# A change to a kernel

A Trainium2 kernel in Tile for eight cores. Each change is traced through the code before it is run; then its result is given, and at the end why.

## The inputs

From the reference program:

~~~python
kernel_name = 'mk_adaln_d1_jaxref_r8_d2fa8e'
~~~

The reference program's inputs, by name, type and shape, before any split over the cores:

~~~text
L0_attn_x: bfloat16 [2, 512, 256]
L0_attn_w_qkv: bfloat16 [256, 768]
L0_attn_w_o: bfloat16 [256, 256]
L0_attn_dw1: bfloat16 [256, 1, 4, 128]
L0_attn_qkw: bfloat16 [1, 4, 128, 4, 16]
L0_attn_dd_w: bfloat16 [256, 1, 64]
L0_ffn_router_w: bfloat16 [256, 8]
L0_ffn_gate_w: bfloat16 [8, 256, 256]
L0_ffn_up_w: bfloat16 [8, 256, 256]
L0_ffn_down_w: bfloat16 [8, 256, 256]
L0_ffn_shared_gate_w: bfloat16 [256, 256]
L0_ffn_shared_up_w: bfloat16 [256, 256]
L0_ffn_shared_down_w: bfloat16 [256, 256]
L0_c: bfloat16 [2, 256]
L0_wmod: bfloat16 [256, 1536]
~~~

## The kernel

This version passes the check below.

~~~python
import numpy as np
from concourse import mybir, bass
from concourse.libnrt import PhysicalAddress, get_dma_mask_from_physical, logical_to_physical_core_id
F32 = mybir.dt.float32
F16 = mybir.dt.float16
BF = mybir.dt.bfloat16
U32 = mybir.dt.uint32
ACTF = mybir.ActivationFunctionType
ALU = mybir.AluOpType
AX = mybir.AxisListType
POOL = mybir.EngineType.Pool
NODE = 128
def input_shard_spec():
    return {"L0_attn_x": ("core_a", ("core_b", "hbm"), None), "L0_c": ("core_a", None)}
def peers(arm):
    base = (arm.logical - arm.logical % 8) % NODE
    return arm.logical % 8, [
        logical_to_physical_core_id(base + r, arm.node_id_4, trn_type="TRN2") for r in range(8)
    ]
def send(src_phys, dst_phys, mask, src, dst, sem):
    legal = get_dma_mask_from_physical(src_phys, dst_phys)
    mask &= legal
    pa = PhysicalAddress.from_phys(dst_phys)
    return bass.RemoteDMATransfer(
        dma_engine_mask=mask, srcs=[src], dsts=[bass.Dst(dst, rid=pa.rid, pnc=pa.pnc, write_sem=sem)]
    )
def bc(ap, axis, n):
    u = ap.unsqueeze(axis)
    shape = list(u.shape)
    shape[axis] = n
    return u.to_broadcast(shape)
def kernel(tc, ins, outs):
    nc = tc.nc
    with (
        tc.sbuf_pool(name="sb", bufs=1) as sb,
        tc.sbuf_pool(name="wk", bufs=2) as wk,
        tc.sbuf_pool(name="wk4", bufs=4) as wk4,
        tc.psum_pool(name="ps", bufs=1) as ps,
    ):
        got = [
            sb.tile([128, 4, 512], F16, name="rq"),
            sb.tile([128, 4, 128], F16, name="rA"),
            sb.tile([128, 4, 128], F16, name="rB"),
            sb.tile([128, 4, 256], F16, name="ro"),
            sb.tile([128, 8, 256], BF, name="fin"),
            sb.tile([128, 4, 256], F16, name="rv"),
        ]
        zz = sb.tile([128, 512], F16, name="zz")
        ones = sb.tile([128, 128], F32, name="ones")
        nc.gpsimd.memset(ones[:], 1.0)
        nc.vector.memset(got[4][:, 0:5, :], 0.0)
        nc.gpsimd.memset(got[4][:, 5:8, :], 0.0)
        nc.vector.memset(zz[:], 0.0)
        with tc.collective(replica_groups=[list(range(8))], shared_outs=[t[:] for t in got], sems=6) as cc:
            with tc.manual_schedule():
                body(tc, nc, cc, ins, outs, sb, wk, wk4, ps, got, zz, ones)
def body(tc, nc, cc, ins, outs, sb, wk, wk4, ps, got, zz, ones):
    pe, dve, act, pool, sp = nc.tensor, nc.vector, nc.scalar, nc.gpsimd, nc.sync
    rq, rA, rB, ro, fin, rv = got
    x, c = ins["L0_attn_x"], ins["L0_c"]
    psL = lambda: ps.tile([128, 512], F32, tag="L", bufs=3, name="psL")
    psU = lambda: ps.tile([128, 512], F32, tag="U", bufs=2, name="psU")
    psO = lambda: ps.tile([128, 512], F32, tag="O", bufs=2, name="psO")
    psM = lambda: ps.tile([128, 512], F32, tag="M", bufs=1, name="psM")
    xt = sb.tile([128, 256], BF, name="xt")
    cT = sb.tile([128, 2], BF, name="cT")
    wmod = sb.tile([128, 2, 1536], BF, name="wmod")
    dw1 = sb.tile([128, 2, 512], BF, name="dw1")
    wqkv = sb.tile([128, 2, 768], BF, name="wqkv")
    qkw = sb.tile([128, 4, 64], BF, name="qkw")
    ddw = sb.tile([128, 2, 64], BF, name="ddw")
    wo = sb.tile([128, 2, 256], BF, name="wo")
    rw = sb.tile([128, 2, 8], BF, name="rw")
    wmv = ins["L0_wmod"][:, :].rearrange("(k p) f -> p k f", p=128)
    sp.dma_start(out=xt[:], in_=x[0])
    with nc.allow_non_contiguous_dma(reason="tiny"):
        act.dma_start(out=cT[:], in_=c[0].rearrange("(k p) -> p k", p=128))
    sp.dma_start(out=wmod[:, :, 0:512], in_=wmv[:, :, 0:512])
    act.dma_start(out=dw1[:], in_=ins["L0_attn_dw1"][:, :, :, :].rearrange("(k p) g c f -> p k (g c f)", p=128))
    wqv = ins["L0_attn_w_qkv"][:, :].rearrange("(k p) f -> p k f", p=128)
    with nc.allow_non_contiguous_dma(reason="half rows"):
        sp.dma_start(out=wqkv[:, :, 512:768], in_=wqv[:, :, 512:768])
        sp.dma_start(out=wqkv[:, :, 0:512], in_=wqv[:, :, 0:512])
    with nc.allow_non_contiguous_dma(reason="small rows"):
        sp.dma_start(out=qkw[:], in_=ins["L0_attn_qkw"][0].rearrange("c k i n -> k c (i n)"))
        sp.dma_start(out=ddw[:], in_=ins["L0_attn_dd_w"][:, 0, :].rearrange("(k p) m -> p k m", p=128))
        sp.dma_start(out=rw[:], in_=ins["L0_ffn_router_w"][:, :].rearrange("(k p) f -> p k f", p=128))
    sp.dma_start(out=wo[:], in_=ins["L0_attn_w_o"][:, :].rearrange("(k p) f -> p k f", p=128))
    sp.dma_start(out=wmod[:, :, 512:1536], in_=wmv[:, :, 512:1536])
    def warm(n, cols=512):
        t = psM()
        for _ in range(n):
            pe.matmul(t[:, 0:cols], lhsT=zz[:, 0:128], rhs=zz[:, 0:cols], start=True, stop=True)
    warm(6)
    mhalf = sb.tile([128, 4], F32, name="mhalf")
    id32 = sb.tile([128, 128], F32, name="id32")
    idf = sb.tile([128, 128], F16, name="idf")
    idb = sb.tile([128, 128], BF, name="idb")
    cm = sb.tile([128, 512], BF, name="cm")
    iot = sb.tile([128, 8], U32, name="iot")
    onef = sb.tile([128, 128], F16, name="onef")
    scr = sb.tile([128, 1], F32, name="scr")
    Sel = sb.tile([128, 8, 128], F16, name="Sel")
    eps = sb.tile([128, 1], F32, name="eps")
    pool.memset(mhalf[:], -0.5)
    pool.memset(eps[:], 1e-5)
    sel = dict(pattern=[[-1, 128]], base=0, channel_multiplier=1)
    pool.affine_select(out=id32[:], in_=ones[:], compare_op=ALU.is_equal, fill=0.0, **sel)
    act.activation(scr[:], ones[:, 0:1], ACTF.Gelu_apprx_tanh)
    pool.memset(cm[:], 0.0)
    pool.affine_select(out=cm[:, 384:512], in_=cm[:, 384:512], compare_op=ALU.is_ge, fill=-1.0e30, **sel)
    pool.iota(iot[:], pattern=[[1, 8]], base=0, channel_multiplier=0, allow_small_or_imprecise_dtypes=True)
    pool.memset(onef[:], 1.0)
    sq = sb.tile([128, 4, 2, 17], F32, name="sq")
    pool.memset(sq[:, :, :, 16:17], 16e-6)
    dve.tensor_copy(idf[:], id32[:])
    dve.tensor_copy(idb[:], id32[:])
    dve.tensor_copy(Sel[:].rearrange("p a (h n) -> p a h n", n=16), bc(idf[:].rearrange("p (a n) -> p a n", n=16), 2, 8))
    def ln_stats(src, nm):
        st = sb.tile([128, 6], F32, name=nm + "st")
        mv = sb.tile([128, 2], F32, name=nm + "mv")
        rs = sb.tile([128, 1], F32, name=nm + "rs")
        dve.bn_stats(st[:], src)
        dve.bn_aggr(mv[:], st[:])
        dve.tensor_scalar(rs[:], mv[:, 1:2], 1e-5, None, ALU.add)
        pool.tensor_tensor(rs[:], rs[:], mhalf[:, 0:1], ALU.pow)
        return mv, rs
    mv1, rs1 = ln_stats(xt[:], "a")
    th = sb.tile([128, 2], F32, name="th")
    ch = sb.tile([128, 2], F32, name="ch")
    s32 = sb.tile([128, 2], F32, name="s32")
    r1 = sb.tile([128, 2], F32, name="r1")
    sp3 = sb.tile([128, 2, 3], BF, name="sp3")
    act.activation(th[:], cT[:], ACTF.Tanh, scale=0.5)
    dve.tensor_scalar(ch[:], cT[:], 0.5, None, ALU.mult)
    dve.scalar_tensor_tensor(s32[:], th[:], 1.0, ch[:], ALU.add, ALU.mult)
    dve.tensor_copy(sp3[:, :, 0], s32[:])
    xn = sb.tile([128, 256], F32, name="xn")
    dve.tensor_sub(sp3[:, :, 1], s32[:], sp3[:, :, 0])
    dve.tensor_scalar(xn[:], xt[:], mv1[:, 0:1], rs1[:], ALU.subtract, ALU.mult)
    dve.tensor_sub(r1[:], s32[:], sp3[:, :, 0])
    dve.tensor_sub(sp3[:, :, 2], r1[:], sp3[:, :, 1])
    modc = sb.tile([128, 12], F32, name="modc")
    pm = psU()
    for blk in range(4):
        for k in range(2):
            pe.matmul(pm[:, blk * 2 : blk * 2 + 2], lhsT=wmod[:, k, blk * 128 : blk * 128 + 128], rhs=sp3[:, k, 0:2],
                      start=k == 0, stop=k == 1)
    ptk = [psL(), psL()]
    for k in range(2):
        pe.transpose(ptk[k][:, 0:128], xn[:, k * 128 : (k + 1) * 128], id32[:])
    dve.tensor_reduce(modc[:, 0:4], pm[:, 0:8].rearrange("p (a b) -> p a b", b=2), AX.X, ALU.add)
    dve.tensor_scalar(modc[:, 2:4], modc[:, 2:4], 1.0, None, ALU.add)
    sa, ca, sb2, cb = modc[:, 0:2], modc[:, 2:4], modc[:, 6:8], modc[:, 8:10]
    hT = sb.tile([128, 2, 128], F16, name="hT")
    act.activation(hT[:, 0, :], ptk[0][:, 0:128], ACTF.Identity, bias=sa[:, 0:1], scale=ca[:, 0:1])
    dve.tensor_scalar(hT[:, 1, :], ptk[1][:, 0:128], ca[:, 1:2], sa[:, 1:2], ALU.mult, ALU.add)
    warm(2)
    def exchange(i, src, to=(0, 1, 2, 3)):
        for arm in tc.SwitchCoreId([POOL], n=4 * NODE):
            me, phys = peers(arm)
            gg, b = me % 4, me // 4
            cc.remote_dma_fused([
                send(phys[me], phys[b * 4 + j], 0xF << (4 * j), src(j), got[i][:, gg, :], cc.sems[i].sem)
                for j in to
            ])
    wqk = sb.tile([128, 2, 2, 256], BF, name="wqk")
    for a in range(2):
        for k in range(2):
            (pool if (a, k) == (1, 1) else dve).tensor_copy(wqk[:, k, a, :].rearrange("p (h n) -> p h n", n=16),
                                                           wqkv[:, k, a * 256 : a * 256 + 256].rearrange("p (n h) -> p h n", h=16))
    pv = psL()
    for k in range(2):
        pe.matmul(pv[:, 0:256], lhsT=hT[:, k, :], rhs=wqkv[:, k, 512:768].rearrange("p (n h) -> p h n", h=16),
                  start=k == 0, stop=k == 1)
    pay = sb.tile([128, 768], F16, name="pay")
    act.copy(pay[:, 512:768], pv[:, 0:256])
    exchange(5, lambda j: pay[:, 512:768])
    dwh = sb.tile([128, 4, 128], F16, name="dwh")
    for a in range(2):
        pt = psL()
        for ci in range(2):
            c0 = (2 * a + ci) * 128
            for k in range(2):
                pe.matmul(pt[:, ci * 128 : (ci + 1) * 128], lhsT=dw1[:, k, c0 : c0 + 128], rhs=hT[:, k, :],
                          start=k == 0, stop=k == 1)
        act.activation(dwh[:, 2 * a : 2 * a + 2, :].rearrange("p a t -> p (a t)"), pt[:, 0:256], ACTF.Gelu_apprx_tanh)
    wd = [psU(), psU()]
    pqk = [psL(), psL()]
    def proj(which):
        for j in range(2):
            for k in range(2):
                pe.matmul(pqk[which][:, j * 128 : (j + 1) * 128], lhsT=wqk[:, k, which, 128 * j : 128 * j + 128],
                          rhs=hT[:, k, :], start=k == 0, stop=k == 1)
    def dyn(a):
        for ci in (2 * a, 2 * a + 1):
            pe.matmul(wd[a][:, ci % 2 * 64 : ci % 2 * 64 + 64], lhsT=dwh[:, ci, :], rhs=qkw[:, ci, :],
                      start=True, stop=True)
    proj(0)
    dyn(0)
    proj(1)
    dyn(1)
    pdd = psO()
    for k in range(2):
        pe.matmul(pdd[:, 0:64], lhsT=hT[:, k, :], rhs=ddw[:, k, :], start=k == 0, stop=k == 1)
    warm(12)
    dd = sb.tile([128, 2, 2, 16], F32, name="dd")
    act.activation(pay[:, 0:256], pqk[0][:, 0:256], ACTF.Copy, scale=0.25)
    act.copy(pay[:, 256:512], pqk[1][:, 0:256])
    act.activation(dd[:].rearrange("p a b m -> p (a b m)"), pdd[:, 0:64], ACTF.Tanh)
    W = [w[:, 0:128].rearrange("p (c i n) -> p c i n", i=4, n=16) for w in wd]
    Am = sb.tile([128, 4, 2, 2, 64], F16, name="Am")
    ss = sb.tile([128, 4, 2], F32, name="ss")
    rr = sb.tile([128, 4, 2], F32, name="rr")
    w1 = sb.tile([128, 4, 2, 16], F32, name="w1")
    w2 = sb.tile([128, 4, 2, 16], F32, name="w2")
    pr = [[sb.tile([128, 2, 16, 16], F32, name=f"pr{a}{i}") for i in range(2)] for a in range(2)]
    tt = [sb.tile([128, 2, 256], F32, name=f"tt{a}") for a in range(2)]
    def rms(a):
        cs = slice(2 * a, 2 * a + 2)
        dve.tensor_copy(w1[:, cs], W[a][:, :, 0:2, :])
        dve.tensor_mul(sq[:, cs, :, 0:16], w1[:, cs], w1[:, cs])
        dve.tensor_reduce(ss[:, cs], sq[:, cs], AX.X, ALU.add)
        dve.tensor_scalar(w2[:, cs], W[a][:, :, 2:4, :], 4.0, None, ALU.mult)
    def rpow(a, i):
        cs = slice(2 * a, 2 * a + 2)
        pool.tensor_tensor(rr[:, cs, i], ss[:, cs, i], mhalf[:, 0:2], ALU.pow)
    def outer(a, i):
        cs = slice(2 * a, 2 * a + 2)
        u1, u2 = w1[:, cs, i, :], w2[:, cs, i, :]
        o_, i_ = (u2, u1) if a == 0 else (u1, u2)
        dve.tensor_mul(pr[a][i][:], bc(o_, 3, 16), bc(i_, 2, 16))
    def mix1(a):
        for ci in range(2):
            act.activation(tt[a][:, ci, :], pr[a][1][:, ci].rearrange("p m n -> p (m n)"), ACTF.Copy,
                           scale=rr[:, 2 * a + ci, 1:2])
            dg = tt[a][:, ci, 0:256:17]
            pool.tensor_add(dg, dg, dd[:, a, ci])
    def mix0(a):
        for ci in range(2):
            dve.scalar_tensor_tensor(Am[:, :, a, ci, :], pr[a][0][:, ci].rearrange("p (g m) n -> p g (m n)", g=4),
                                     rr[:, 2 * a + ci, 0:1], tt[a][:, ci, :].rearrange("p (g f) -> p g f", g=4),
                                     ALU.mult, ALU.add)
    rms(0)
    rpow(0, 1)
    exchange(0, lambda j: pay[:, 0:512])
    rpow(0, 0)
    outer(0, 1)
    dve.tensor_scalar(dd[:, :, 0, :], dd[:, :, 0, :], 1.0, None, ALU.add)
    outer(0, 0)
    mix1(0)
    act.activation(scr[:], ones[:, 0:1], ACTF.Exp)
    rms(1)
    rpow(1, 1)
    mix0(0)
    outer(1, 1)
    AT = sb.tile([128, 4, 128], F16, name="AT")
    pa = [psL(), psL()]
    for j in range(4):
        pe.matmul(pa[j // 2][:, j % 2 * 128 : j % 2 * 128 + 128], lhsT=Am[:, j, 0].rearrange("p c f -> p (c f)"),
                  rhs=idf[:], start=True, stop=True)
    pm = psO()
    for blk in range(4, 12):
        for k in range(2):
            pe.matmul(pm[:, blk * 3 : blk * 3 + 3], lhsT=wmod[:, k, blk * 128 : blk * 128 + 128],
                      rhs=sp3[:, k, :], start=k == 0, stop=k == 1)
    warm(5)
    act.copy(AT[:, 0:2].rearrange("p j t -> p (j t)"), pa[0][:, 0:256])
    dve.tensor_copy(AT[:, 2:4].rearrange("p j t -> p (j t)"), pa[1][:, 0:256])
    exchange(1, lambda j: AT[:, j, :])
    rpow(1, 0)
    outer(1, 0)
    mix1(1)
    mix0(1)
    dve.tensor_reduce(modc[:, 4:12], pm[:, 12:36].rearrange("p (a b) -> p a b", b=3), AX.X, ALU.add)
    dve.tensor_scalar(modc[:, 8:10], modc[:, 8:10], 1.0, None, ALU.add)
    exchange(2, lambda j: Am[:, j, 1].rearrange("p c f -> p (c f)"))
    cc.wait_inc(cc.sems[5], 16, acquire=[rv[:]])
    cc.wait_inc(cc.sems[0], 16, acquire=[rq[:]])
    cc.wait_inc(cc.sems[1], 16, acquire=[rA[:]])
    qT = lambda r, j: rq[:, r, j * 128 : (j + 1) * 128]
    kT = lambda r, j: rq[:, r, 256 + j * 128 : 384 + j * 128]
    kT_ = lambda n, j: rq[:, 0:n, 256 + j * 128 : 384 + j * 128]
    vv = lambda r: rv[:, r, :]
    kx = sb.tile([128, 2, 4, 512], F16, name="kx")
    qx = [sb.tile([128, 2, 4, 128], F16, name=f"qx{r}") for r in range(4)]
    vx = [sb.tile([128, 4, 256], F16, name=f"vx{r}") for r in range(4)]
    op = sb.tile([128, 4, 256], F16, name="op")
    ats = {}
    def selp(r, ci, ps_=psM, on_dve=False):
        pa = ps_()
        for m in range(4):
            pe.matmul(pa[:, m * 128 : (m + 1) * 128], lhsT=Sel[:, ci * 4 + m, :], rhs=rA[:, r, :],
                      start=True, stop=True)
        at = wk4.tile([128, 4, 128], F16, name="at")
        (dve.tensor_copy if on_dve else act.copy)(at[:].rearrange("p m t -> p (m t)"), pa[:])
        ats[r, ci] = at
    def mult(r, ci, eng1=dve):
        src, dst = ((qT, qx[r][:, :, :, :]), (kT, kx[:, :, :, r * 128 : (r + 1) * 128]))[ci]
        for j in range(2):
            (eng1 if j else dve).tensor_mul(dst[:, j], bc(src(r, j), 1, 4), ats[r, ci][:])
    def buildv(r, n, eng):
        eng.tensor_mul(
            vx[r][:, n, :].rearrange("p (h m) -> p h m", m=16),
            vv(r).rearrange("p (h m) -> p h m", m=16), bc(rB[:, r, 64 + n * 16 : 80 + n * 16], 1, 16))
    def selh(r, ci, h, ps_, on_dve=False):
        pa = ps_()
        for m in range(2):
            pe.matmul(pa[:, m * 128 : (m + 1) * 128], lhsT=Sel[:, ci * 4 + 2 * h + m, :], rhs=rA[:, r, :],
                      start=True, stop=True)
        at = sb.tile([128, 2, 128], F16, tag="ah", bufs=8, name="ah")
        (dve.tensor_copy if on_dve else act.copy)(at[:].rearrange("p m t -> p (m t)"), pa[:, 0:256])
        ats[r, ci, h] = at
    def multh(r, ci, h, split=False):
        hs = slice(2 * h, 2 * h + 2)
        dst = (qx[r][:, :, hs, :], kx[:, :, hs, r * 128 : (r + 1) * 128])[ci]
        src = rq[:, r, ci * 256 : ci * 256 + 256].rearrange("p (j t) -> p j t", j=2)
        at = ats[r, ci, h]
        for eng, js in ((dve, slice(0, 1)), (pool, slice(1, 2))) if split else ((dve, slice(0, 2)),):
            n = js.stop - js.start
            eng.tensor_mul(dst[:, js], bc(src[:, js], 2, 2), bc(at[:], 1, n))
    class Item:
        pass
    plan = [(0, (0, 1), 0), (1, (0, 1), 1), (1, (2, 3), 1)] + [(2, (n,), 2) for n in range(4)]
    plan += [(3, (n,), 3) for n in range(4)] + [(0, (2, 3), 4)]
    part0 = sb.tile([128, 256], F16, name="part0")
    items = []
    for i, (r, hs_, g) in enumerate(plan):
        t = Item()
        t.r, t.hs, t.g, t.na = r, hs_, g, len(hs_)
        t.ext, t.nb, t.w = (r + 1) * 128, r + 1, (r + 1) * 128 * len(hs_)
        t.first = i == 0 or plan[i - 1][2] != g
        t.last = i == len(plan) - 1 or plan[i + 1][2] != g
        items.append(t)
    def logits(t, parts=(0, 1)):
        if 0 in parts:
            t.pl = psL()
        for a, n in enumerate(t.hs):
            c0 = a * t.ext
            for j in range(2) if 0 in parts else ():
                pe.matmul(t.pl[:, c0 : c0 + t.ext], lhsT=qx[t.r][:, j, n, :], rhs=kT_(t.nb, j), start=j == 0, stop=False)
            for j in range(2) if 1 in parts else ():
                pe.matmul(t.pl[:, c0 : c0 + t.ext], lhsT=qT(t.r, j), rhs=kx[:, j, n, 0 : t.ext], start=False, stop=j == 1)
        t.ng = wk4.tile([128, 2], F32, name="ng")
        t.su = wk4.tile([128, 2], F32, name="su")
        t.P = wk4.tile([128, 512], F16, name="P")
    def rowmax(t):
        t.ml = wk4.tile([128, 512], F32, name="ml")
        for a in range(t.na):
            cs = slice(a * t.ext, (a + 1) * t.ext)
            dve.tensor_tensor_reduce(t.ml[:, cs], t.pl[:, cs], cm[:, 512 - t.ext : 512], -1.0, 3.0e38, ALU.add, ALU.min,
                                     t.ng[:, a : a + 1])
    def expo(t):
        for a in range(t.na):
            cs = slice(a * t.ext, (a + 1) * t.ext)
            act.activation(t.P[:, cs], t.ml[:, cs], ACTF.Exp, bias=t.ng[:, a : a + 1], scale=-1.0,
                           accum_out=t.su[:, a : a + 1])
    def diag(t):
        ri = wk4.tile([128, 2], F32, name="ri")
        dve.reciprocal(ri[:, 0 : t.na], t.su[:, 0 : t.na])
        t.dg = wk4.tile([128, 2, 128], F16, name="dg")
        pool.affine_select(out=t.dg[:, 0 : t.na, :], in_=bc(ri[:, 0 : t.na], 2, 128), compare_op=ALU.is_equal,
                           fill=0.0, pattern=[[0, t.na], [-1, 128]], base=0, channel_multiplier=1)
    def transp(t):
        pp = psM()
        for a in range(t.na):
            for b in range(t.nb):
                bs = slice(a * t.ext + b * 128, a * t.ext + (b + 1) * 128)
                pe.matmul(pp[:, bs], lhsT=t.P[:, bs], rhs=t.dg[:, a, :], start=True, stop=True)
        t.PT = wk4.tile([128, 512], F16, name="PT")
        act.copy(t.PT[:, 0 : t.w], pp[:, 0 : t.w])
    def pv_(t):
        t.pu = psU()
        t.o = psO()[:, 0:256] if t.first else items[items.index(t) - 1].o
        if t.g == 4:
            pe.matmul(t.o, lhsT=idf[:], rhs=part0[:], start=True, stop=False)
        mm = []
        for a, n in enumerate(t.hs):
            for b in range(t.nb):
                bs = slice(a * t.ext + b * 128, a * t.ext + (b + 1) * 128)
                mm.append((0, t.pu[:, a * 256 : a * 256 + 256], t.PT[:, bs], vv(b), b == 0, b == t.nb - 1))
                for j in range(2):
                    js = slice(j * 128, (j + 1) * 128)
                    mm.append((1, t.o[:, js], vx[b][:, n, js], t.PT[:, bs],
                               t.first and a == 0 and b == 0 and j == 0 and t.g != 4, False))
        if t.g == 4:
            mm.sort(key=lambda m: m[0])
        for _, o_, l_, r_, st_, sp_ in mm:
            pe.matmul(o_, lhsT=l_, rhs=r_, start=st_, stop=sp_)
    def zmul(t):
        t.Z = wk4.tile([128, 2, 256], F16, name="Z")
        n0 = t.hs[0]
        for h in ((slice(0, 1), slice(1, 2)) if t.g == 4 else (slice(0, t.na),)):
            n = h.stop - h.start
            dve.tensor_mul(
                t.Z[:, h, :].rearrange("p a (h m) -> p a h m", m=16),
                t.pu[:, h.start * 256 : h.stop * 256].rearrange("p (a h m) -> p a h m", a=n, m=16),
                bc(rB[:, t.r, (n0 + h.start) * 16 : (n0 + h.stop) * 16].rearrange("p (a m) -> p a m", m=16), 2, 16))
        t.zs = [t.Z[:, a, :] for a in range(t.na)]
        if not t.first:
            t.zs = items[items.index(t) - 1].zs + t.zs
        while t.g != 4 and not (t.g == 3 and t.last) and len(t.zs) > 1:
            zs = wk4.tile([128, 256], F16, name="zs")
            dve.tensor_add(zs[:], t.zs[0], t.zs[1])
            t.zs = [zs[:]] + t.zs[2:]
    def zadd(t):
        if not t.last:
            return
        for i, z in enumerate(t.zs):
            for j in range(2):
                js = slice(j * 128, (j + 1) * 128)
                pe.matmul(t.o[:, js], lhsT=z[:, js], rhs=idf[:], start=False, stop=i == len(t.zs) - 1 and j == 1)
        act.copy(part0[:] if t.g == 0 else op[:, t.r, :], t.o)
    gate = sb.tile([128, 2, 2], F32, name="gate")
    gt = sb.tile([128, 2, 2], F32, name="gt")
    wor = sb.tile([128, 2, 256], F16, name="wor")
    woT = sb.tile([128, 2, 256], F16, name="woT")
    gab = sb.tile([128, 256], F32, name="gab")
    rgab = sb.tile([128, 256], F32, name="rgab")
    dgb = sb.tile([128, 2, 128], F16, name="dgb")
    dgr = sb.tile([128, 2, 128], F16, name="dgr")
    rgb = sb.tile([128, 2], F32, name="rgb")
    ga, gb = gate[:, 0, :], gate[:, 1, :]
    def side1():
        raw = modc[:].rearrange("p (a b) -> p a b", a=2)[:, :, 4:6]
        pool.tensor_scalar(gt[:], raw, 0.0, 0.5, ALU.is_ge, ALU.mult)
        pool.tensor_scalar(gate[:], raw, 0.25, None, ALU.max)
        pool.tensor_tensor(gt[:], gt[:], gate[:], ALU.add)
        pool.tensor_scalar(gate[:], raw, -0.25, -0.25, ALU.min, ALU.add)
        pool.tensor_tensor(gate[:], gt[:], gate[:], ALU.add)
    def side2():
        dve.reciprocal(rgb[:], gb)
        for k in range(2):
            act.activation(wor[:, k, :].rearrange("p (h n) -> p h n", n=16),
                           wo[:, k, :].rearrange("p (n h) -> p h n", h=16), ACTF.Copy, scale=ga[:, k : k + 1])
            pool.affine_select(out=dgb[:, k, :], in_=gb[:, k : k + 1].to_broadcast([128, 128]),
                               compare_op=ALU.is_equal, fill=0.0, **sel)
            pool.affine_select(out=dgr[:, k, :], in_=rgb[:, k : k + 1].to_broadcast([128, 128]),
                               compare_op=ALU.is_equal, fill=0.0, **sel)
    def side3():
        pw = psL()
        for j in range(2):
            for k in range(2):
                pe.matmul(pw[:, j * 256 + k * 128 : j * 256 + (k + 1) * 128], lhsT=wor[:, k, 128 * j : 128 * j + 128],
                          rhs=idf[:], start=True, stop=True)
        act.copy(woT[:].rearrange("p a b -> p (a b)"), pw[:])
    def side4():
        pg = psL()
        for k in range(2):
            pe.matmul(pg[:, k * 128 : (k + 1) * 128], lhsT=onef[:], rhs=dgb[:, k, :], start=True, stop=True)
        act.copy(gab[:], pg[:, 0:256])
        pr_ = psL()
        for k in range(2):
            pe.matmul(pr_[:, k * 128 : (k + 1) * 128], lhsT=onef[:], rhs=dgr[:, k, :], start=True, stop=True)
        act.copy(rgab[:], pr_[:, 0:256])
    def front(t):
        logits(t)
        rowmax(t)
        expo(t)
    vq = [(0, 0), (0, 1), (1, 0), (1, 1), (1, 2), (1, 3), (0, 2), (0, 3)] + [(r, n) for r in (2, 3) for n in range(4)]
    def vchunk(k):
        for _ in range(k):
            if vq:
                r, n = vq.pop(0)
                buildv(r, n, pool)
    I = items
    N = len(items)
    selh(0, 0, 0, psU)
    selh(0, 1, 0, psO, on_dve=True)
    selh(1, 0, 0, psU)
    selh(1, 1, 0, psO)
    selh(0, 1, 1, psM)
    selh(1, 0, 1, psL)
    selh(1, 1, 1, psL)
    selp(2, 0, psU)
    multh(0, 0, 0)
    multh(0, 1, 0, True)
    logits(I[0])
    multh(1, 0, 0)
    multh(1, 1, 0, True)
    multh(0, 1, 1)
    rowmax(I[0])
    expo(I[0])
    logits(I[1])
    cc.wait_inc(cc.sems[2], 16, acquire=[rB[:]])
    multh(1, 0, 1)
    vchunk(2)
    selp(2, 1, psO)
    multh(1, 1, 1)
    diag(I[0])
    rowmax(I[1])
    logits(I[2])
    expo(I[1])
    transp(I[0])
    mult(2, 0)
    logits(I[3], (0,))
    pv_(I[0])
    vchunk(2)
    rowmax(I[2])
    diag(I[1])
    expo(I[2])
    transp(I[1])
    mult(2, 1)
    logits(I[3], (1,))
    selp(3, 0, psL)
    zmul(I[0])
    vchunk(2)
    diag(I[2])
    rowmax(I[3])
    expo(I[3])
    extra = {
        1: [lambda: selp(3, 1)],
        2: [lambda: mult(3, 0)],
        3: [side1, lambda: mult(3, 1)],
        6: [lambda: selh(0, 0, 1, psM)],
        7: [lambda: multh(0, 0, 1), side2],
        10: [lambda: exchange(3, lambda j: op[:, j, :], (1, 2))],
    }
    wgu = sb.tile([128, 9, 2, 2, 256], BF, name="wgu")
    wdn = sb.tile([128, 9, 2, 256], BF, name="wdn")
    pool.tensor_copy(wgu[0:1, :, :, :, 0], rA[0:1, 0, 0:36].rearrange("p (a b c) -> p a b c", a=9, b=2))
    pool.tensor_copy(wdn[0:1, :, :, 0], rA[0:1, 0, 0:18].rearrange("p (a b) -> p a b", a=9))
    for j, nm in enumerate(("gate", "up")):
        for k in range(2):
            sp.dma_start(
                out=wgu[:, 0:8, k, j, :],
                in_=ins[f"L0_ffn_{nm}_w"][:, k * 128 : (k + 1) * 128, :].rearrange("e p f -> p e f"),
            )
        sp.dma_start(
            out=wgu[:, 8, :, j, :], in_=ins[f"L0_ffn_shared_{nm}_w"][:, :].rearrange("(k p) f -> p k f", p=128)
        )
    for k in range(2):
        sp.dma_start(
            out=wdn[:, 0:8, k, :],
            in_=ins["L0_ffn_down_w"][:, k * 128 : (k + 1) * 128, :].rearrange("e p f -> p e f"),
        )
    sp.dma_start(out=wdn[:, 8, :, :], in_=ins["L0_ffn_shared_down_w"][:, :].rearrange("(k p) f -> p k f", p=128))
    for i in range(1, N):
        t = I[i]
        if i + 2 < N:
            diag(I[i + 2])
        vchunk(2)
        if i >= 2:
            zmul(I[i - 1])
        if i + 3 < N:
            logits(I[i + 3])
            rowmax(I[i + 3])
        if i + 1 < N:
            transp(I[i + 1])
        if i + 3 < N:
            expo(I[i + 3])
        pv_(t)
        zadd(I[i - 1])
        for f in extra.get(i, []):
            f()
    zmul(items[-1])
    zadd(items[-1])
    exchange(3, lambda j: op[:, j, :], (0, 3))
    cc.wait_inc(cc.sems[3], 16, acquire=[ro[:]])
    side3()
    side4()
    act.activation(scr[:], ones[:, 0:1], ACTF.Sqrt)
    py = psU()
    pe.matmul(py[:, 0:256], lhsT=idb[:], rhs=xt[:], start=True, stop=False)
    warm(5)
    for s_ in range(4):
        for j in range(2):
            pe.matmul(py[:, 0:256], lhsT=ro[:, s_, j * 128 : (j + 1) * 128], rhs=woT[:, j, :], start=False,
                      stop=s_ == 3 and j == 1)
    warm(5)
    x2 = sb.tile([128, 256], F32, name="x2")
    x2g = sb.tile([128, 256], F16, name="x2g")
    xc = sb.tile([128, 256], F16, name="xc")
    st2 = sb.tile([128, 6], F32, name="st2")
    mv2 = sb.tile([128, 2], F32, name="mv2")
    rs2 = sb.tile([128, 1], F32, name="rs2")
    drs = sb.tile([128, 128], F16, name="drs")
    dve.bn_stats(st2[:], py[:, 0:256])
    dve.bn_aggr(mv2[:], st2[:])
    act.activation(rs2[:], mv2[:, 1:2], ACTF.Sqrt, bias=eps[:], scale=1.0)
    dve.tensor_scalar(xc[:], py[:, 0:256], mv2[:, 0:1], None, ALU.subtract)
    dve.reciprocal(rs2[:], rs2[:])
    dve.tensor_scalar(drs[:], idf[:], rs2[:], None, ALU.mult)
    act.copy(x2[:], py[:, 0:256])
    pool.tensor_mul(x2g[:], x2[:], rgab[:])
    h2T = sb.tile([128, 2, 128], F16, name="h2T")
    ptk = [psL(), psL()]
    for k in range(2):
        pe.matmul(ptk[k][:, 0:128], lhsT=xc[:, k * 128 : (k + 1) * 128], rhs=drs[:], start=True, stop=True)
    act.activation(h2T[:, 0, :], ptk[0][:, 0:128], ACTF.Identity, bias=sb2[:, 0:1], scale=cb[:, 0:1])
    act.activation(scr[:], ones[:, 0:1], ACTF.Tanh)
    dve.tensor_scalar(h2T[:, 1, :], ptk[1][:, 0:128], cb[:, 1:2], sb2[:, 1:2], ALU.mult, ALU.add)
    warm(2)
    plg = psL()
    for k in range(2):
        pe.matmul(plg[:, 0:8], lhsT=h2T[:, k, :], rhs=rw[:, k, :], start=k == 0, stop=k == 1)
    psh = psO()
    for j in range(2):
        for h in range(2):
            for k in range(2):
                pe.matmul(psh[:, (2 * j + h) * 128 : (2 * j + h + 1) * 128], lhsT=wgu[:, 8, k, j, h * 128 : (h + 1) * 128],
                          rhs=h2T[:, k, :], start=j == h == k == 0, stop=j == h == k == 1)
    pf = psO()
    pe.matmul(pf[:, 0:256], lhsT=idf[:], rhs=x2g[:], start=True, stop=False)
    mx = sb.tile([128, 8], F32, name="mx")
    ix = sb.tile([128, 8], U32, name="ix")
    oh = sb.tile([128, 8], F16, name="oh")
    sc = sb.tile([128, 1], F32, name="sc")
    sg = sb.tile([128, 1], F16, name="sg")
    dve.max(mx[:], plg[:, 0:8])
    act.activation(sc[:], mx[:, 0:1], ACTF.Tanh, scale=0.5)
    dve.max_index(ix[:], mx[:], plg[:, 0:8])
    dve.tensor_tensor(oh[:], iot[:], ix[:, 0:1].to_broadcast([128, 8]), ALU.is_equal)
    mb = sb.tile([128, 8, 128], F16, name="mb")
    hxe = sb.tile([128, 8, 2, 128], F16, name="hxe")
    pmk = [psL(), psL(), psM(), psL()]
    for q in range(4):
        for e in range(2):
            pe.matmul(pmk[q][:, e * 128 : (e + 1) * 128],
                      lhsT=oh[:, 2 * q + e : 2 * q + e + 1].to_broadcast([128, 128]), rhs=idf[:], start=True, stop=True)
    tsh = sb.tile([128, 256], F32, name="tsh")
    shT = sb.tile([128, 2, 128], F16, name="shT")
    sgb = sb.tile([128, 128], F32, name="sgb")
    sg2 = sb.tile([128, 128], F32, name="sg2")
    flat = lambda t: t[:].rearrange("p a b -> p (a b)")
    for k in range(2):
        dve.tensor_mul(hxe[:, 0:2, k, :], bc(h2T[:, k, :], 1, 2), pmk[0][:, 0:256].rearrange("p (e t) -> p e t", e=2))
    dve.tensor_scalar(sg[:], sc[:], 0.5, 0.5, ALU.mult, ALU.add)
    for q in (1, 2, 3, 0):
        es = slice(2 * q, 2 * q + 2)
        act.copy(mb[:, es, :].rearrange("p e t -> p (e t)"), pmk[q][:, 0:256])
        for k in range(2) if q else ():
            dve.tensor_mul(hxe[:, es, k, :], bc(h2T[:, k, :], 1, 2), mb[:, es, :])
    act.activation(tsh[:], psh[:, 0:256], ACTF.Tanh, scale=0.5)
    dve.scalar_tensor_tensor(tsh[:], tsh[:], 1.0, psh[:, 0:256], ALU.add, ALU.mult)
    dve.scalar_tensor_tensor(flat(shT), tsh[:], 0.5, psh[:, 256:512], ALU.mult, ALU.mult)
    def ffn_in(pt, j, hs, qs):
        for q in qs:
            for k in range(2):
                for e in (2 * q, 2 * q + 1):
                    for h in hs:
                        pe.matmul(pt[h][:, h * 128 : h * 128 + 128], lhsT=wgu[:, e, k, j, h * 128 : (h + 1) * 128],
                                  rhs=hxe[:, e, k, :], start=e == 0 and k == 0 and (h == 0 or pt[0] is not pt[1]),
                                  stop=e == 7 and k == 1 and h == hs[-1])
    gsc = sb.tile([128, 2, 128], F32, name="gsc")
    gs2 = sb.tile([128, 2, 128], F32, name="gs2")
    tse = sb.tile([128, 2, 128], F32, name="tse")
    hse = sb.tile([128, 2, 128], F16, name="hse")
    hxd = sb.tile([128, 2, 8, 128], F16, name="hxd")
    pgt = psU()
    ffn_in([pgt, pgt], 0, (0, 1), (0, 1))
    pss = psM()
    pe.matmul(pss[:, 0:128], lhsT=sg[:, 0:1].to_broadcast([128, 128]), rhs=idf[:], start=True, stop=True)
    act.copy(sgb[:], pss[:, 0:128])
    act.activation(sg2[:], pss[:, 0:128], ACTF.Square, scale=0.5**0.5)
    ffn_in([pgt, pgt], 0, (0, 1), (2, 3))
    for h in range(2):
        hs = slice(h * 128, (h + 1) * 128)
        dve.tensor_mul(gsc[:, h, :], pgt[:, hs], sgb[:])
        act.activation(tse[:, h, :], gsc[:, h, :], ACTF.Tanh, scale=0.5)
        dve.tensor_mul(gs2[:, h, :], pgt[:, hs], sg2[:])
    pup = [psU(), psL()]
    ffn_in(pup, 1, (0,), range(4))
    for k in range(2):
        pe.matmul(pf[:, 0:256], lhsT=shT[:, k, :], rhs=wdn[:, 8, k, :], start=False, stop=False)
    ffn_in(pup, 1, (1,), range(4))
    for h in range(2):
        dve.scalar_tensor_tensor(gs2[:, h, :], tse[:, h, :], 1.0, gs2[:, h, :], ALU.add, ALU.mult)
    for h in range(2):
        hs = slice(h * 128, (h + 1) * 128)
        dve.tensor_mul(hse[:, h, :], gs2[:, h, :], pup[h][:, hs])
        for es in (slice(0, 4), slice(4, 8)):
            dve.tensor_mul(hxd[:, h, es, :], bc(hse[:, h, :], 1, 4), mb[:, es, :])
    for k in range(2):
        for e in range(8):
            pe.matmul(pf[:, 0:256], lhsT=hxd[:, k, e, :], rhs=wdn[:, e, k, :], start=False, stop=e == 7 and k == 1)
    y = sb.tile([128, 256], BF, name="y")
    dve.tensor_mul(y[:], pf[:, 0:256], gab[:])
    for arm in tc.SwitchCoreId([POOL], n=4 * NODE):
        me, phys = peers(arm)
        cc.remote_dma_fused([send(phys[me], phys[0], 0xFFFF, y[:], fin[:, me, :], cc.sems[4].sem)])
        if me == 0:
            cc.wait_inc(cc.sems[4], 96, acquire=[fin[:]])
    sp.dma_start(out=outs[0][:, :, :].flatten_outer_dims().rearrange("(r p) d -> p r d", p=128), in_=fin[:])
~~~

## The check

Each version is built for the chip and then run in the instruction-level simulator with its race detector on. The run must end, and the outputs must be finite and agree with the reference within bounds. A version can fail by a data race, a semaphore race, a deadlock, NaN or inf, wrong values, a read of memory that it has not written, or a refusal by the build. The simulator fills memory that was never written with NaN and refuses most reads of bytes that still belong to an earlier tile. Tile gives a tile its slot at its first write; tiles of one tag take their slots in the order in which the code first writes them, while other ready work may be reordered; a deadlock over slots is found when the kernel is built.

## Change 1, to the kernel above

~~~diff
--- before.py
+++ after.py
@@ -38,12 +38,11 @@
         tc.psum_pool(name="ps", bufs=1) as ps,
     ):
         got = [
-            sb.tile([128, 4, 512], F16, name="rq"),
+            sb.tile([128, 4, 768], F16, name="rq"),
             sb.tile([128, 4, 128], F16, name="rA"),
             sb.tile([128, 4, 128], F16, name="rB"),
             sb.tile([128, 4, 256], F16, name="ro"),
             sb.tile([128, 8, 256], BF, name="fin"),
-            sb.tile([128, 4, 256], F16, name="rv"),
         ]
         zz = sb.tile([128, 512], F16, name="zz")
         ones = sb.tile([128, 128], F32, name="ones")
@@ -51,12 +50,12 @@
         nc.vector.memset(got[4][:, 0:5, :], 0.0)
         nc.gpsimd.memset(got[4][:, 5:8, :], 0.0)
         nc.vector.memset(zz[:], 0.0)
-        with tc.collective(replica_groups=[list(range(8))], shared_outs=[t[:] for t in got], sems=6) as cc:
+        with tc.collective(replica_groups=[list(range(8))], shared_outs=[t[:] for t in got], sems=5) as cc:
             with tc.manual_schedule():
                 body(tc, nc, cc, ins, outs, sb, wk, wk4, ps, got, zz, ones)
 def body(tc, nc, cc, ins, outs, sb, wk, wk4, ps, got, zz, ones):
     pe, dve, act, pool, sp = nc.tensor, nc.vector, nc.scalar, nc.gpsimd, nc.sync
-    rq, rA, rB, ro, fin, rv = got
+    rq, rA, rB, ro, fin = got
     x, c = ins["L0_attn_x"], ins["L0_c"]
     psL = lambda: ps.tile([128, 512], F32, tag="L", bufs=3, name="psL")
     psU = lambda: ps.tile([128, 512], F32, tag="U", bufs=2, name="psU")
@@ -76,12 +75,11 @@
     with nc.allow_non_contiguous_dma(reason="tiny"):
         act.dma_start(out=cT[:], in_=c[0].rearrange("(k p) -> p k", p=128))
     sp.dma_start(out=wmod[:, :, 0:512], in_=wmv[:, :, 0:512])
-    act.dma_start(out=dw1[:], in_=ins["L0_attn_dw1"][:, :, :, :].rearrange("(k p) g c f -> p k (g c f)", p=128))
     wqv = ins["L0_attn_w_qkv"][:, :].rearrange("(k p) f -> p k f", p=128)
-    with nc.allow_non_contiguous_dma(reason="half rows"):
+    act.dma_start(out=wqkv[:, :, 0:512], in_=wqv[:, :, 0:512])
+    sp.dma_start(out=dw1[:], in_=ins["L0_attn_dw1"][:, :, :, :].rearrange("(k p) g c f -> p k (g c f)", p=128))
+    with nc.allow_non_contiguous_dma(reason="small rows"):
         sp.dma_start(out=wqkv[:, :, 512:768], in_=wqv[:, :, 512:768])
-        sp.dma_start(out=wqkv[:, :, 0:512], in_=wqv[:, :, 0:512])
-    with nc.allow_non_contiguous_dma(reason="small rows"):
         sp.dma_start(out=qkw[:], in_=ins["L0_attn_qkw"][0].rearrange("c k i n -> k c (i n)"))
         sp.dma_start(out=ddw[:], in_=ins["L0_attn_dd_w"][:, 0, :].rearrange("(k p) m -> p k m", p=128))
         sp.dma_start(out=rw[:], in_=ins["L0_ffn_router_w"][:, :].rearrange("(k p) f -> p k f", p=128))
@@ -113,6 +111,8 @@
     pool.memset(onef[:], 1.0)
     sq = sb.tile([128, 4, 2, 17], F32, name="sq")
     pool.memset(sq[:, :, :, 16:17], 16e-6)
+    ddm = sb.tile([128, 4, 2, 64], F16, name="ddm")
+    pool.memset(ddm[:], 0.0)
     dve.tensor_copy(idf[:], id32[:])
     dve.tensor_copy(idb[:], id32[:])
     dve.tensor_copy(Sel[:].rearrange("p a (h n) -> p a h n", n=16), bc(idf[:].rearrange("p (a n) -> p a n", n=16), 2, 8))
@@ -152,10 +152,69 @@
     dve.tensor_reduce(modc[:, 0:4], pm[:, 0:8].rearrange("p (a b) -> p a b", b=2), AX.X, ALU.add)
     dve.tensor_scalar(modc[:, 2:4], modc[:, 2:4], 1.0, None, ALU.add)
     sa, ca, sb2, cb = modc[:, 0:2], modc[:, 2:4], modc[:, 6:8], modc[:, 8:10]
+    wqk = sb.tile([128, 2, 2, 256], BF, name="wqk")
+    def reorder(eng, a, k):
+        eng.tensor_copy(wqk[:, k, a, :].rearrange("p (h n) -> p h n", n=16),
+                        wqkv[:, k, a * 256 : a * 256 + 256].rearrange("p (n h) -> p h n", h=16))
+    reorder(pool, 0, 1)
+    reorder(dve, 0, 0)
     hT = sb.tile([128, 2, 128], F16, name="hT")
     act.activation(hT[:, 0, :], ptk[0][:, 0:128], ACTF.Identity, bias=sa[:, 0:1], scale=ca[:, 0:1])
     dve.tensor_scalar(hT[:, 1, :], ptk[1][:, 0:128], ca[:, 1:2], sa[:, 1:2], ALU.mult, ALU.add)
+    reorder(pool, 1, 1)
+    reorder(dve, 1, 0)
     warm(2)
+    dwh = sb.tile([128, 4, 128], F16, name="dwh")
+    wd = [psU(), psU()]
+    pqk = [psO(), psO()]
+    def proj(which):
+        for j in range(2):
+            for k in range(2):
+                pe.matmul(pqk[which][:, j * 128 : (j + 1) * 128], lhsT=wqk[:, k, which, 128 * j : 128 * j + 128],
+                          rhs=hT[:, k, :], start=k == 0, stop=k == 1)
+    def hidden(a, pt):
+        for ci in range(2):
+            c0 = (2 * a + ci) * 128
+            for k in range(2):
+                pe.matmul(pt[:, ci * 128 : (ci + 1) * 128], lhsT=dw1[:, k, c0 : c0 + 128], rhs=hT[:, k, :],
+                          start=k == 0, stop=k == 1)
+    def dyn(a):
+        for ci in (2 * a, 2 * a + 1):
+            pe.matmul(wd[a][:, ci % 2 * 64 : ci % 2 * 64 + 64], lhsT=dwh[:, ci, :], rhs=qkw[:, ci, :],
+                      start=True, stop=True)
+    pv, ph0, ph1 = psL(), psL(), psL()
+    w1 = sb.tile([128, 4, 2, 16], F32, name="w1")
+    w2 = sb.tile([128, 4, 2, 16], F32, name="w2")
+    W = [w[:, 0:128].rearrange("p (c i n) -> p c i n", i=4, n=16) for w in wd]
+    dd = sb.tile([128, 2, 2, 16], F32, name="dd")
+    pay = sb.tile([128, 768], F16, name="pay")
+    pdd = psM()
+    proj(0)
+    dve.tensor_scalar(pay[:, 0:256], pqk[0][:, 0:256], 0.25, None, ALU.mult)
+    hidden(0, ph0)
+    act.activation(dwh[:, 0:2, :].rearrange("p a t -> p (a t)"), ph0[:, 0:256], ACTF.Gelu_apprx_tanh)
+    proj(1)
+    dve.tensor_copy(pay[:, 256:512], pqk[1][:, 0:256])
+    for k in range(2):
+        pe.matmul(pv[:, 0:256], lhsT=hT[:, k, :], rhs=wqkv[:, k, 512:768].rearrange("p (n h) -> p h n", h=16),
+                  start=k == 0, stop=k == 1)
+    act.copy(pay[:, 512:768], pv[:, 0:256])
+    hidden(1, ph1)
+    dyn(0)
+    act.activation(w2[:, 0:2], W[0][:, :, 2:4, :], ACTF.Copy, scale=4.0)
+    act.activation(dwh[:, 2:4, :].rearrange("p a t -> p (a t)"), ph1[:, 0:256], ACTF.Gelu_apprx_tanh)
+    for k in range(2):
+        pe.matmul(pdd[:, 0:64], lhsT=hT[:, k, :], rhs=ddw[:, k, :], start=k == 0, stop=k == 1)
+    act.activation(dd[:].rearrange("p a b m -> p (a b m)"), pdd[:, 0:64], ACTF.Tanh)
+    act.activation(dd[:, :, 0, :], dd[:, :, 0, :], ACTF.Copy, bias=1.0)
+    dyn(1)
+    act.activation(w2[:, 2:4], W[1][:, :, 2:4, :], ACTF.Copy, scale=4.0)
+    warm(12)
+    d0 = ddm[:].rearrange("p j c f -> p (j c f)")
+    for ci in range(2):
+        for j in range(4):
+            o0 = j * 128 + ci * 64 + 4 * j
+            pool.tensor_copy(d0[:, o0 : o0 + 52 : 17], dd[:, 0, ci, 4 * j : 4 * j + 4])
     def exchange(i, src, to=(0, 1, 2, 3)):
         for arm in tc.SwitchCoreId([POOL], n=4 * NODE):
             me, phys = peers(arm)
@@ -164,56 +223,9 @@
                 send(phys[me], phys[b * 4 + j], 0xF << (4 * j), src(j), got[i][:, gg, :], cc.sems[i].sem)
                 for j in to
             ])
-    wqk = sb.tile([128, 2, 2, 256], BF, name="wqk")
-    for a in range(2):
-        for k in range(2):
-            (pool if (a, k) == (1, 1) else dve).tensor_copy(wqk[:, k, a, :].rearrange("p (h n) -> p h n", n=16),
-                                                           wqkv[:, k, a * 256 : a * 256 + 256].rearrange("p (n h) -> p h n", h=16))
-    pv = psL()
-    for k in range(2):
-        pe.matmul(pv[:, 0:256], lhsT=hT[:, k, :], rhs=wqkv[:, k, 512:768].rearrange("p (n h) -> p h n", h=16),
-                  start=k == 0, stop=k == 1)
-    pay = sb.tile([128, 768], F16, name="pay")
-    act.copy(pay[:, 512:768], pv[:, 0:256])
-    exchange(5, lambda j: pay[:, 512:768])
-    dwh = sb.tile([128, 4, 128], F16, name="dwh")
-    for a in range(2):
-        pt = psL()
-        for ci in range(2):
-            c0 = (2 * a + ci) * 128
-            for k in range(2):
-                pe.matmul(pt[:, ci * 128 : (ci + 1) * 128], lhsT=dw1[:, k, c0 : c0 + 128], rhs=hT[:, k, :],
-                          start=k == 0, stop=k == 1)
-        act.activation(dwh[:, 2 * a : 2 * a + 2, :].rearrange("p a t -> p (a t)"), pt[:, 0:256], ACTF.Gelu_apprx_tanh)
-    wd = [psU(), psU()]
-    pqk = [psL(), psL()]
-    def proj(which):
-        for j in range(2):
-            for k in range(2):
-                pe.matmul(pqk[which][:, j * 128 : (j + 1) * 128], lhsT=wqk[:, k, which, 128 * j : 128 * j + 128],
-                          rhs=hT[:, k, :], start=k == 0, stop=k == 1)
-    def dyn(a):
-        for ci in (2 * a, 2 * a + 1):
-            pe.matmul(wd[a][:, ci % 2 * 64 : ci % 2 * 64 + 64], lhsT=dwh[:, ci, :], rhs=qkw[:, ci, :],
-                      start=True, stop=True)
-    proj(0)
-    dyn(0)
-    proj(1)
-    dyn(1)
-    pdd = psO()
-    for k in range(2):
-        pe.matmul(pdd[:, 0:64], lhsT=hT[:, k, :], rhs=ddw[:, k, :], start=k == 0, stop=k == 1)
-    warm(12)
-    dd = sb.tile([128, 2, 2, 16], F32, name="dd")
-    act.activation(pay[:, 0:256], pqk[0][:, 0:256], ACTF.Copy, scale=0.25)
-    act.copy(pay[:, 256:512], pqk[1][:, 0:256])
-    act.activation(dd[:].rearrange("p a b m -> p (a b m)"), pdd[:, 0:64], ACTF.Tanh)
-    W = [w[:, 0:128].rearrange("p (c i n) -> p c i n", i=4, n=16) for w in wd]
     Am = sb.tile([128, 4, 2, 2, 64], F16, name="Am")
     ss = sb.tile([128, 4, 2], F32, name="ss")
     rr = sb.tile([128, 4, 2], F32, name="rr")
-    w1 = sb.tile([128, 4, 2, 16], F32, name="w1")
-    w2 = sb.tile([128, 4, 2, 16], F32, name="w2")
     pr = [[sb.tile([128, 2, 16, 16], F32, name=f"pr{a}{i}") for i in range(2)] for a in range(2)]
     tt = [sb.tile([128, 2, 256], F32, name=f"tt{a}") for a in range(2)]
     def rms(a):
@@ -221,7 +233,6 @@
         dve.tensor_copy(w1[:, cs], W[a][:, :, 0:2, :])
         dve.tensor_mul(sq[:, cs, :, 0:16], w1[:, cs], w1[:, cs])
         dve.tensor_reduce(ss[:, cs], sq[:, cs], AX.X, ALU.add)
-        dve.tensor_scalar(w2[:, cs], W[a][:, :, 2:4, :], 4.0, None, ALU.mult)
     def rpow(a, i):
         cs = slice(2 * a, 2 * a + 2)
         pool.tensor_tensor(rr[:, cs, i], ss[:, cs, i], mhalf[:, 0:2], ALU.pow)
@@ -234,54 +245,56 @@
         for ci in range(2):
             act.activation(tt[a][:, ci, :], pr[a][1][:, ci].rearrange("p m n -> p (m n)"), ACTF.Copy,
                            scale=rr[:, 2 * a + ci, 1:2])
-            dg = tt[a][:, ci, 0:256:17]
-            pool.tensor_add(dg, dg, dd[:, a, ci])
+            if a == 1:
+                dg = tt[a][:, ci, 0:256:17]
+                pool.tensor_add(dg, dg, dd[:, a, ci])
     def mix0(a):
         for ci in range(2):
             dve.scalar_tensor_tensor(Am[:, :, a, ci, :], pr[a][0][:, ci].rearrange("p (g m) n -> p g (m n)", g=4),
                                      rr[:, 2 * a + ci, 0:1], tt[a][:, ci, :].rearrange("p (g f) -> p g f", g=4),
                                      ALU.mult, ALU.add)
+    exchange(0, lambda j: pay[:])
     rms(0)
     rpow(0, 1)
-    exchange(0, lambda j: pay[:, 0:512])
     rpow(0, 0)
     outer(0, 1)
-    dve.tensor_scalar(dd[:, :, 0, :], dd[:, :, 0, :], 1.0, None, ALU.add)
     outer(0, 0)
     mix1(0)
     act.activation(scr[:], ones[:, 0:1], ACTF.Exp)
+    pa = [psL(), psL()]
+    for j in range(4):
+        pe.matmul(pa[j // 2][:, j % 2 * 128 : j % 2 * 128 + 128], lhsT=ddm[:, j].rearrange("p c f -> p (c f)"),
+                  rhs=idf[:], start=j % 2 == 0, stop=False)
+    mix0(0)
     rms(1)
     rpow(1, 1)
-    mix0(0)
-    outer(1, 1)
     AT = sb.tile([128, 4, 128], F16, name="AT")
-    pa = [psL(), psL()]
     for j in range(4):
         pe.matmul(pa[j // 2][:, j % 2 * 128 : j % 2 * 128 + 128], lhsT=Am[:, j, 0].rearrange("p c f -> p (c f)"),
-                  rhs=idf[:], start=True, stop=True)
+                  rhs=idf[:], start=False, stop=j % 2 == 1)
     pm = psO()
     for blk in range(4, 12):
         for k in range(2):
             pe.matmul(pm[:, blk * 3 : blk * 3 + 3], lhsT=wmod[:, k, blk * 128 : blk * 128 + 128],
                       rhs=sp3[:, k, :], start=k == 0, stop=k == 1)
     warm(5)
-    act.copy(AT[:, 0:2].rearrange("p j t -> p (j t)"), pa[0][:, 0:256])
-    dve.tensor_copy(AT[:, 2:4].rearrange("p j t -> p (j t)"), pa[1][:, 0:256])
+    for h in range(2):
+        act.copy(AT[:, 2 * h : 2 * h + 2].rearrange("p j t -> p (j t)"), pa[h][:, 0:256])
     exchange(1, lambda j: AT[:, j, :])
+    outer(1, 1)
     rpow(1, 0)
+    mix1(1)
     outer(1, 0)
-    mix1(1)
     mix0(1)
     dve.tensor_reduce(modc[:, 4:12], pm[:, 12:36].rearrange("p (a b) -> p a b", b=3), AX.X, ALU.add)
     dve.tensor_scalar(modc[:, 8:10], modc[:, 8:10], 1.0, None, ALU.add)
     exchange(2, lambda j: Am[:, j, 1].rearrange("p c f -> p (c f)"))
-    cc.wait_inc(cc.sems[5], 16, acquire=[rv[:]])
     cc.wait_inc(cc.sems[0], 16, acquire=[rq[:]])
     cc.wait_inc(cc.sems[1], 16, acquire=[rA[:]])
     qT = lambda r, j: rq[:, r, j * 128 : (j + 1) * 128]
     kT = lambda r, j: rq[:, r, 256 + j * 128 : 384 + j * 128]
     kT_ = lambda n, j: rq[:, 0:n, 256 + j * 128 : 384 + j * 128]
-    vv = lambda r: rv[:, r, :]
+    vv = lambda r: rq[:, r, 512:768]
     kx = sb.tile([128, 2, 4, 512], F16, name="kx")
     qx = [sb.tile([128, 2, 4, 128], F16, name=f"qx{r}") for r in range(4)]
     vx = [sb.tile([128, 4, 256], F16, name=f"vx{r}") for r in range(4)]
~~~

### Trace

1. The hunks, in order.
 - `rq` grows to [128,4,768] F16; `rv` is dropped; `sems=6` becomes 5; `got` unpacks to five names.
 - DMA: `dw1` moves to sp; `wqkv[:, :, 0:512]` moves to act, outside the non-contiguous scope.
 - New `ddm` [128,4,2,64] F16, zeroed on Pool.
 - `reorder` calls move ahead of and around `hT`.
 - The projection block is rewritten: `pqk` moves to tag O, `pdd` to M; `ph0`, `pv`, `ph1` are in L. `w2` and the +1 on `dd` go to ACT, and the `pay` q/k copies go to DVE. Pool fills diagonals of `ddm`.
 - `exchange(5)` and its wait go; `exchange(0)` sends all of `pay`; `vv` reads `rq`.
 - `mix1(0)` no longer adds `dd`; `pa` accumulates `ddm` and then `Am`.
 - `AT` copies go to ACT; `rms`, `outer` and `mix` are reordered.

2. Exchange and semaphores. The payload is `pay[:]`, 768 wide, and the destination `got[i][:, gg, :]` is `rq[:, gg, :]`, also 768. Writers of `pay`: DVE 0:256, DVE 256:512, ACT 512:768, all ahead of `exchange(0, lambda j: pay[:])`. Each receiver gets 4 senders times a 4-bit mask (`0xF << (4 * j)`), 16 increments, matching `cc.wait_inc(cc.sems[0], 16, acquire=[rq[:]])`. The remaining indices are 0..4 with `sems=5`; `fin` is still got[4] with sems[4]. The one wait on sems[5] went with its exchange. `vv` = `rq[:, r, 512:768]` is exactly the v part, and every use of it comes after the sems[0] wait. No `rv` name survives. This closes.

3. DMA scope. Could the unwrapped `wqkv[:, :, 0:512]` be refused? Its runs are 512 bf16, 1024 B, out of a 768-wide row. `wmod[:, :, 0:512]` is the same shape with the same run length, and is issued unwrapped. The 512:768 half stays wrapped. The last dim is contiguous in both, so this closes.

4. PSUM slots by first write.
 - U (2): `pm`, `wd[0]`, `wd[1]`. `wd[1]` needs `pm` read, which is the `tensor_reduce` into `modc[:, 0:4]`, ahead of `hT`.
 - L (3): `ptk[0]`, `ptk[1]`, `ph0`, `pv`, `ph1`, `pa[0]`, `pa[1]`. The `tile()` order `pv, ph0, ph1` does not count. `pv` needs `ptk[0]` read (ACT, `hT`); `ph1` needs `ptk[1]` read (DVE, `hT`); `pa[0]` needs `ph0` read by its Gelu; `pa[1]` needs the `pv` copy.
 - O (2): `pqk[0]`, `pqk[1]`, `pm`. `pm` needs the DVE copy of `pqk[0]`. The later `selh(1,1,0,psO)` needs this `pm` reduced, and that reduce stands before the selh calls.
 - M (1): the warm(2) tile, `pdd`, the warm(12) tile. The last waits for the Tanh read of `pdd`.
 Each needed reader stands earlier in the code.

5. Circular waits by engine order. ACT runs Gelu(`ph0`), copy `pv`, `w2[:, 0:2]`, Gelu(`ph1`), Tanh, +1, `w2[:, 2:4]`. PE runs proj(0), hidden(0), proj(1), pv, hidden(1), dyn(0), pdd, dyn(1), warm. `w2[:, 0:2]` waits dyn(0), which waits on Gelu(`ph0`), earlier on ACT. dyn(1) waits Gelu(`ph1`), which waits hidden(1), earlier on PE. warm(12) waits Tanh, which waits pdd. On DVE, `reorder(dve, 0, 0)` waits only for a load; on Pool, `reorder(pool, 0, 1)` follows the first `rpow`-style pow of `ln_stats` and also waits only for a load. `exchange(0)` on Pool follows the `ddm` copies, which need `dd`. Nothing before `dd` needs a later Pool instruction. No cycle.

6. Does the `ddm` diagonal land right? `Am[:, g, a, ci, f]` has f = 16m + n, and the old addition went to index 17M of 256, with M = 4g + m: group g, f = 16m + (4g + m) = 17m + 4g. The new offset is `o0 = j * 128 + ci * 64 + 4 * j`, step 17, four elements. For j=0, ci=0 it gives 0,17,34,51. For j=2, ci=0 it gives 264 = 256 + 8, then +17. For j=3, ci=1 it starts at 460 and the slice ends at 512, the exact extent. Elements read are `dd[:, 0, ci, 4j:4j+4]`, count 4 against 4. All other elements are the zero from the memset, the same engine and the same tile, with the dependency tracked by Tile. Correct values.

7. The +1: the old line added 1 to `dd[:, :, 0, :]`; the new ACT Copy computes in + 1.0 over the same slice, in place with identical patterns, before the `ddm` copies and before `mix1(1)`. Is a Copy with an immediate bias legal? The Trainium skill (ScalarE: Activation LUTs) gives func(scale*in+bias) with immediate scale and bias, and names constant addition as work of this engine. It is SBUF fp32 in and out. Whether the builder takes a float bias on Copy is not printed; nothing printed refuses it.

8. Accumulation in `pa`. First four matmuls: j=0 `start=True` on pa[0] cols 0:128, j=1 `start=False` on 128:256; j=2 and 3 likewise on pa[1]. Does j=1 add to stale data? The Trainium skill (PSUM) says the first flagged matmul clears the bits over the whole 2 KiB bank in the quadrants it writes, and M is 128 here, so all four. j=1 finds clear bits and overwrites. The `Am` matmuls then have `start=False`, find set bits on all 256 columns and add. No other flagged matmul touches these banks between: warm uses M, `pm` uses O. Sum = (ddm + Am) transposed, the old `AT`. `mix0(0)` stands before the `Am` matmuls in the code. `stop=j % 2 == 1` closes on the last, as `psh` does for several column blocks. Operands are F16 on both sides.

9. `w1`, `w2`, `rr`, `tt`. `rms` writes `w1` and `ss`; `w2` comes from ACT with scale 4.0 over `W[a][:, :, 2:4, :]`, shape [128,2,2,16] on both sides, read from PSUM, which ACT may do. `outer(0, 1)` reads both after. ACT and DVE both read `wd[a]`, a collision if simultaneous. Under Tile, same-bank pairs of two engines within a tensor are serialized. `rms(1)` and `rpow(1, 1)` precede `mix1(1)`, and `rpow(1, 0)` and `outer(1, 0)` precede `mix0(1)`. `mix1(1)` keeps its diagonal addition. No read precedes its write.

10. DVE copies into `pay` read one PSUM input and write F16 to SBUF, legal; scale 0.25 is kept on q only, as before. `reorder` covers all four (a,k) pairs: (0,1), (0,0), (1,1), (1,0), each before its `proj`. Pool touches only SBUF: `wqkv`, `wqk`, `dd`, `ddm`. Space: `rq` gains 2048 B, `rv` frees 2048 B, `ddm` adds 1024 B per partition; a rough sum near 170 KiB stays well below 208.

11. Weighing. No fault was met. The riskiest new access is the second pass into `pa` with `start=False`, closed by `start=j % 2 == 0` on the `ddm` matmul that clears each bank once. Left over are the float bias on Copy and unseen builder checks. The forecast is a pass.

Verdict before the run: it passes the check (chance of passing: 88 in 100).

### Result

The version passed the check.

## Why change 1 passed

A near version read memory that it had not written, or went out of bounds:

~~~text
concourse.bass_interp.WorkerFailure: Worker process crashed during simulation: 1 (exit code 1), 2 (exit code 1), 3 (exit code 1), 4 (exit code 1), 5 (exit code 1), 6 (exit code 1), 7 (exit code 1), 8 (exit code 1)
Worker 1 raised RuntimeError: Attempt to read data for sbuf tensor dwh_224 (id: 46) accessed memory that's uninitialized
(The other workers' errors are in this exception's `raised`, and on stderr.)
~~~

From that version to this one:

~~~diff
--- before.py
+++ after.py
@@ -184,16 +184,4 @@
                       start=True, stop=True)
     pv, ph0, ph1 = psL(), psL(), psL()
-    proj(0)
-    hidden(0, ph0)
-    proj(1)
-    for k in range(2):
-        pe.matmul(pv[:, 0:256], lhsT=hT[:, k, :], rhs=wqkv[:, k, 512:768].rearrange("p (n h) -> p h n", h=16),
-                  start=k == 0, stop=k == 1)
-    hidden(1, ph1)
-    dyn(0)
-    pdd = psM()
-    for k in range(2):
-        pe.matmul(pdd[:, 0:64], lhsT=hT[:, k, :], rhs=ddw[:, k, :], start=k == 0, stop=k == 1)
-    dyn(1)
     w1 = sb.tile([128, 4, 2, 16], F32, name="w1")
     w2 = sb.tile([128, 4, 2, 16], F32, name="w2")
@@ -201,12 +189,24 @@
     dd = sb.tile([128, 2, 2, 16], F32, name="dd")
     pay = sb.tile([128, 768], F16, name="pay")
+    pdd = psM()
+    proj(0)
     dve.tensor_scalar(pay[:, 0:256], pqk[0][:, 0:256], 0.25, None, ALU.mult)
+    hidden(0, ph0)
     act.activation(dwh[:, 0:2, :].rearrange("p a t -> p (a t)"), ph0[:, 0:256], ACTF.Gelu_apprx_tanh)
+    proj(1)
     dve.tensor_copy(pay[:, 256:512], pqk[1][:, 0:256])
+    for k in range(2):
+        pe.matmul(pv[:, 0:256], lhsT=hT[:, k, :], rhs=wqkv[:, k, 512:768].rearrange("p (n h) -> p h n", h=16),
+                  start=k == 0, stop=k == 1)
     act.copy(pay[:, 512:768], pv[:, 0:256])
+    hidden(1, ph1)
+    dyn(0)
     act.activation(w2[:, 0:2], W[0][:, :, 2:4, :], ACTF.Copy, scale=4.0)
     act.activation(dwh[:, 2:4, :].rearrange("p a t -> p (a t)"), ph1[:, 0:256], ACTF.Gelu_apprx_tanh)
+    for k in range(2):
+        pe.matmul(pdd[:, 0:64], lhsT=hT[:, k, :], rhs=ddw[:, k, :], start=k == 0, stop=k == 1)
     act.activation(dd[:].rearrange("p a b m -> p (a b m)"), pdd[:, 0:64], ACTF.Tanh)
     act.activation(dd[:, :, 0, :], dd[:, :, 0, :], ACTF.Copy, bias=1.0)
+    dyn(1)
     act.activation(w2[:, 2:4], W[1][:, :, 2:4, :], ACTF.Copy, scale=4.0)
     warm(12)
~~~

The easiest break is the code order in the rewritten projection block. Tile derives a dependency from the accesses traced so far, so a matmul written above the activation that fills its operand gets no wait on it. In the near version `dyn(0)` and `dyn(1)` stood above both writes of `dwh`, the `ACTF.Gelu_apprx_tanh` activations. `dyn` reads `lhsT=dwh[:, ci, :]`, and the message names `dwh_224` as "uninitialized".

This version puts the Gelu of `dwh[:, 0:2, :]` after `hidden(0, ph0)` and before `dyn(0)`, and the Gelu of `dwh[:, 2:4, :]` before `dyn(1)`. `dyn(0)` reads chunks 0 and 1, `dyn(1)` chunks 2 and 3, so each has its writer above it. The message decides the rule (no read before a write); the code shows the order.

The other new risk, the two-pass sum in `pa`, holds by `start=j % 2 == 0`. The PSUM page of the Trainium skill says that flag clears a whole bank's bits over the quadrants written, so column block 1 overwrites and the `Am` pass adds. `exchange(0, lambda j: pay[:])` stands after all three writes of `pay`, and `vv` reads `rq` after the wait on `cc.sems[0]`.

On a chip. No chip run of this version is shown, and a pass in the simulator leaves that open.

The trace in hindsight. The forecast was right. Step 5 carries the deciding order, Gelu of `ph0` before `dyn(0)` and Gelu of `ph1` before `dyn(1)`, but uses it only to rule out a cycle; step 9 closes reads before writes in one sentence without naming `dwh`.

Step 10's four `reorder` pairs recount to four, each before its `proj`. Step 8's "the old `AT`" holds only up to rounding: `dd` is now rounded to F16 in `ddm` before the sum, where it was added in F32 to `tt` before `Am` was rounded.

The pass settles step 7's doubt about the float bias on Copy for build and simulator. Step 10's "rough sum near 170 KiB" is not itemised in the trace; the tile shapes in the code add up to about 168 KiB.

To carry over. When a block of matmuls and activations is regrouped under Tile, check for every operand tile that its writer stands above its reader in the code, here both halves of `dwh` above `dyn(0)` and `dyn(1)`.
